# A change to a kernel

A Trainium2 kernel in raw Bass. Each change is traced through the code before it is run; then its result is given, and at the end why.

## The inputs

From the reference program:

~~~python
kernel_name = 'mk_gnn_preln_d2_gnn_r64_05f278'
~~~

The reference program's inputs, by name, type and shape:

~~~text
x: float32 [100000, 64]
src: int32 [50000]
dst: int32 [50000]
edge_type_8: int32 [50000]
L0_gnn_W0: float32 [64, 64]
L0_gnn_b0: float32 [64]
L0_gnn_W1: float32 [64, 64]
L0_gnn_b1: float32 [64]
L0_gnn_W2: float32 [64, 64]
L0_gnn_b2: float32 [64]
L1_gnn_rel_weight: float32 [8, 4, 64, 64]
L1_gnn_attn_vec: float32 [8, 4, 64]
L1_gnn_rel_emb: float32 [8, 64]
~~~

## The kernel

This version passes the check below. Parts that the changes do not touch are left out, as marked.

~~~python
from contextlib import ExitStack
import numpy as np
import concourse.bass as bass
from concourse import mybir
F32 = mybir.dt.float32
BF16 = mybir.dt.bfloat16
I32 = mybir.dt.int32
ALU = mybir.AluOpType
ACT = mybir.ActivationFunctionType
AX = mybir.AxisListType
P = 128
N, E, D, R, H = 100000, 50000, 64, 8, 4
C = 8
EC = -(-E // P)
SC = -(-(EC + 1) // C) * C
assert SC == EC + 1
NCH = SC // C
SLOTS = P * SC
ROWS = SLOTS + N
XW = D + 4
# ... lines 21 to 23 left out
LASTP = (N - (ND - 1) * NB) // DC
assert (ND - 4) % 3 == 0 and LASTP * DC == N - (ND - 1) * NB
OUTSIDE = float(1 << 23)
MW = H * D + 2 * H
# ... lines 28 to 34 stand in the diff
            return ctx.enter_context(nc.sbuf_tensor(name, shape, dt))
        def psum(name, shape, dt=F32):
            return ctx.enter_context(nc.psum_tensor(name, shape, dt))
        def sem(name):
            return ctx.enter_context(nc.semaphore(name))
        def dram(name, shape):
            return nc.dram_tensor(name, shape, F32).ap()
        nodes = dram("nodes", (N, XW))
        xslot = dram("xslot", (SLOTS, XW))
# ... lines 44 to 49 stand in the diff
        ones = sb("ones", [P, P])
        diag = sb("diag", [P, P])
        carrym = sb("carrym", [P, P])
        carryt = sb("carryt", [P, P])
# ... lines 54 to 56 left out
        relw = sb("relw", [P, 4, H * D])
        avblk = sb("avblk", [P, 2 * R * H])
        epsln = sb("epsln", [P, 1])
        srci = sb("srci", [P, SC], I32)
        dsti = sb("dsti", [P, SC], I32)
        eti = sb("eti", [P, SC], I32)
        dnext = sb("dnext", [P, 1], I32)
        slotno = sb("slotno", [P, SC], I32)
# ... lines 65 to 69 left out
        cont = sb("cont", [P, SC])
        ends = sb("ends", [P, SC])
        head = sb("head", [P, SC])
        headend = sb("headend", [P, SC])
# ... lines 74 to 77 left out
        tmp = sb("tmp", [P, SC])
        tmp2 = sb("tmp2", [P, SC])
        slotdata = sb("slotdata", [P, SC, 4])
        idx_dst = sb("idx_dst", [P, SC], I32)
        idx_map = sb("idx_map", [P, SC], I32)
# ... lines 83 to 88 stand in the diff
        rows = sb("rows", [P, 2, C, XW])
        rows64 = rows[:].rearrange("p v c f -> p (v c f)")[:, 0:2 * C * D].rearrange("p (v c f) -> p v c f", v=2, f=D)
        xd = sb("xd", [P, 4, C, XW])
        lns = sb("lns", [P, 2, 2 * C, 1])
# ... lines 93 to 104 left out
        prod = sb("prod", [P, C, MW])
# ... lines 106 to 108 left out
        dense_x.append(prod[:].rearrange("p c f -> p (c f)")[:, 0:DC * XW].rearrange("p (c f) -> p c f", f=XW))
        d1, d2, dx, d3 = (outs[:, n, :, :, :].rearrange("p v c f -> p (v c) f") for n in range(4))
        zbuf = sb("zbuf", [P, C, D])
        scan_g, scan_cont, scan_sum = (prod[:].rearrange("p c f -> p (c f)")[:, n * D * (C + 1):(n + 1) * D * (C + 1)]
# ... lines 113 to 118 left out
        score = sb("score", [P, SC, H])
        dots = sb("dots", [P, 2, SC, H])
        smax = sb("smax", [P, SC, H])
        ex4 = sb("ex4", [P, SC, H])
        edge = sb("edge", [P, H])
# ... lines 124 to 127 left out
        ohT = smax[0:R, :, :].rearrange("p c h -> p (c h)")[:, 0:C * P // 2].bitcast(BF16)
        ohc = smax[:, :, :].rearrange("p c h -> p (c h)")[:, C * P // 2:C * P // 2 + C * R // 2].bitcast(BF16)
        rawsb = hT[:].rearrange("p a b -> p (a b)").rearrange("p (c f) -> p c f", f=H * D)
        sqb = outs[:, 2:4, :, :, :].rearrange("p n v c f -> p (n v c f)").rearrange("p (c f) -> p c f", f=H * D)
# ... lines 132 to 138 stand in the diff
        def part(first, n):
            return scratch[:, first:first + n]
        squares, norms = part(0, 2 * CH + C), part(2 * CH + C, 2 * CH + C)
        tanh_in, tanh_out = part(4 * CH + 2 * C, CH + C), part(5 * CH + 3 * C, CH + C)
        logs = part(6 * CH + 4 * C, 3 * CH)
        ka = [part((9 + n) * CH + 4 * C, CH) for n in range(6)]
        kb = [part((15 + n) * CH + 4 * C, CH) for n in range(8)]
        kc = [part((23 + n) * CH + 4 * C, C) for n in range(4)]
        bank = [psum(f"bank{i}", [P, 512]) for i in range(8)]
        s_const = sem("constants_made")
        s_in = sem("inputs_loaded")
        s_pad = sem("pads_set")
        s_padv = sem("attention_pad_set")
        s_nodes = sem("nodes_copied")
        s_prep = sem("prep_step")
        s_prepdiag = sem("prep_operand_ready")
        s_prepact = sem("prep_sqrt")
        s_preppe = sem("prep_product")
        s_idx = sem("index_arrays_ready")
        s_turn, s_turn_sp, s_turn_dve = sem("pool_turn"), sem("sp_turn"), sem("dve_turn")
        s_idxr = sem("indices_staged")
        s_rows = [sem(f"rows_gathered{s}") for s in range(2)]
        s_xst = [sem(f"xslot_stored{s}") for s in range(2)]
        s_map = [sem(f"map_scattered{s}") for s in range(2)]
        sems_dense = {}
        for name in ("xc1", "sq1", "var1", "std1", "h0", "z", "hT", "b1", "b2", "b3", "o1", "o2", "x1", "xc2", "sq2",
                     "var2", "std2", "o3", "step"):
            sems_dense[name] = sem("dense_" + name)
        s_xd = [sem(f"dense_x_loaded{u}") for u in range(3)]
        s_dst1, s_dst2, s_dst3 = sem("dense_rows1_stored"), sem("dense_rows2_stored"), sem("dense_x1_rows3_stored")
        sems_layer = {}
        for name in ("xc1", "sq1", "var1", "std1", "used", "z", "t_ps", "t", "mm", "relu", "back", "u", "xc2", "sq2",
                     "var2", "std2", "o3", "step", "ready", "tiled", "chain", "head", "head_added", "last", "carry"):
            sems_layer[name] = sem("layer_" + name)
        s_self = [sem(f"self_rows_loaded{s}") for s in range(2)]
        s_ust = [sem(f"slots_stored{s}") for s in range(2)]
        s_map_used = sem("row_numbers_made")
        s_loc = [sem(f"attention_rows_loaded{s}") for s in range(2)]
        s_hst = [sem(f"hsrc_stored{s}") for s in range(2)]
        s_out = [sem(f"out_scattered{s}") for s in range(2)]
        sa = {}
        for name in ("step", "bulk", "chain", "ready", "tiled", "hd", "read", "sq", "ps_t", "t", "dots", "used", "seed", "seed_ps", "bulk_pe",
# ... lines 181 to 190 stand in the diff
            v = t[0:SLOTS, :].rearrange("(p j) f -> p j f", j=SC)
            return v if width is None else v[:, :, 0:width]
        def dense_view(t, first):
            return t[first:first + (ND - 1) * NB, :].rearrange("(k p r) f -> k p r f", p=P, r=DC)
        def dense_last(t, first):
            return t[first + (ND - 1) * NB:first + N, :].rearrange("(p r) f -> p r f", r=DC)
        def dense_at(t, first, k):
            if isinstance(k, int) and k == ND - 1:
                return dense_last(t, first)
            return dense_view(t, first)[bass.ds(k, 1)].rearrange("k p r f -> (k p) r f")
# ... lines 201 to 204 left out
        class Marks:
            def __init__(self, eng, semaphore):
                self.eng, self.semaphore, self.base, self.n = eng, semaphore, 0, 0
            def __call__(self, ins):
                self.n += 1
                ins.then_inc(self.semaphore, 1)
                return self.n
            def wait(self, mark):
                self.eng.wait_ge(self.semaphore, self.base + mark)
            def restart(self, base):
                self.base, self.n = base, 0
        class Steps:
            def __init__(self, eng, semaphore):
                self.eng, self.semaphore, self.base, self.n = eng, semaphore, 0, 0
            def __call__(self, ins):
                self.n += 1
                ins.then_inc(self.semaphore, 1)
# ... lines 222 to 238 left out
        def load_self(sp, L, i, s):
# ... lines 240 to 244 left out
            if L == 0:
                sp.dma_start(selfr[:, s, :, :], slots_view(xslot)[:, bass.ds(t * C, C), :]).then_inc(s_self[s], 16)
            else:
                sp.dma_start(selfr[:, s, :, 0:D], slots_view(table[L])[:, bass.ds(t * C, C), :]).then_inc(s_self[s], 16)
                if L == 2:
                    sp.dma_start(xd[:, s, :, :], slots_view(xslot)[:, bass.ds(t * C, C), :]).then_inc(s_self[s], 16)
        def store_slots(sp, L, i, s):
# ... lines 252 to 256 left out
            else:
                sp.wait_ge(sems_layer["u"], at_turn(L, t) + 1)
                sp.dma_start(slots_view(x1slot)[:, bass.ds(t * C, C), :], ox[:, s, :, :]).then_inc(s_ust[s], 16)
# ... lines 260 to 281 left out
        def attention_sp(sp):
            def load(i, s):
                k = 2 * i + s
                t = (NCH - 1) - k
                if not (isinstance(k, int) and k < 2):
                    sp.wait_ge(sa["chain"], k - 1)
                    sp.sem_inc(s_turn_sp, 1)
                sp.dma_start(selfr[:, s, :, 0:D], slots_view(table[3])[:, bass.ds(t * C, C), :]).then_inc(s_loc[s], 16)
            def store(i, s):
                t = (NCH - 1) - (2 * i + s)
                sp.wait_ge(s_rows[s], (used(4, i, s) + 1) * (16 * C))
                sp.sem_inc(s_turn_sp, 1)
                sp.dma_start(slots_view(hsrc)[:, bass.ds(t * C, C), :], rows64[:, s, :, :]).then_inc(s_hst[s], 16)
# ... lines 295 to 308 left out
            def load_sources(i, s):
                t = 2 * i + s
                if not (isinstance(t, int) and t < 2):
                    sp.wait_ge(sm["sources"], 2 * t - 2)
                    sp.sem_inc(s_turn_sp, 1)
                for half in range(2):
                    sp.dma_start(twice[:, s, :, D * half:D * half + D], slots_view(hsrc)[:, bass.ds(t * C, C), :]) \
                        .then_inc(s_src[s], 16)
            def load_x1(i, s):
                t = 2 * i + s
                if not (isinstance(t, int) and t < 2):
                    sp.wait_ge(sm["o"], t - 1)
                    sp.sem_inc(s_turn_sp, 1)
                sp.dma_start(selfr[:, s, :, 0:D], slots_view(x1slot)[:, bass.ds(t * C, C), :]).then_inc(s_x1[s], 16)
            load_sources(0, 0)
            load_sources(0, 1)
            load_x1(0, 0)
# ... lines 326 to 339 stand in the diff
            def free(i, s):
                if isinstance(i, int) and i == 0:
                    return [(sems_layer["used"], 3 * NCH)]
                return [(sa["used"], 2 * i + s - 1), (sa["ps_t"], 2 * i + s - 1), (s_hst[s], 16 * i)]
# ... lines 344 to 371 stand in the diff
                    pool.wait_ge(s_out[s], i * (16 * C))
                stage(idx_out, k, s)
                pool.wait_ge(sm["o"], k + 1)
                pool.wait_ge(s_idxr, 7 * NCH + k + 1)
                pool.sem_inc(s_turn, 1)
                for c in range(C):
                    pool.indirect_dma_start(out=out[:, :],
# ... lines 379 to 395 stand in the diff
            for s in range(2):
                pool.wait_ge(s_out[s], (NCH // 2 + 1 - s) * 16 * C)
        def score_dve(dve):
            done = Marks(dve, sa["step"])
# ... lines 400 to 402 left out
            dot_parts = h0[:].rearrange("p c f -> p (c f)")[:, 0:2 * C * R * H].rearrange("p (a c r h) -> p a c r h", a=2, r=R, h=H)
            def destinations(i, s, first=False):
# ... lines 405 to 408 left out
                dve.sem_inc(s_turn_dve, 1)
                if first:
# ... lines 411 to 432 left out
            def edges(i, s, ahead=True):
# ... lines 434 to 437 left out
                dve.sem_inc(s_turn_dve, 1)
                m = done(V.tensor_tensor(products, rows64[:, s, :, :], hdb[:], ALU.mult))
                done.wait(m)
                dve.sem_inc(s_turn_dve, 1)
# ... lines 442 to 445 left out
                dve.sem_inc(s_turn_dve, 1)
# ... lines 447 to 455 left out
                dve.sem_inc(sa["read"], 1)
# ... lines 457 to 464 left out
            dve.sem_inc(sa["ready"], 1)
# ... lines 466 to 479 left out
            done.wait(edges(NCH // 2, 0, ahead=False))
# ... lines 481 to 484 left out
            def ready(ins):
                ops[0] += 1
                ins.then_inc(sa["bulk_op"], 1)
# ... lines 488 to 553 left out
        def score_act(act):
# ... lines 555 to 570 left out
            def turn(i, s, ahead=2):
                k = 2 * i + s
                act.wait_ge(s_rows[s], (used(4, i, s) + 1) * (16 * C))
                if not (isinstance(k, int) and k == 0):
                    act.wait_ge(sa["used"], k)
                nc.scalar.activation(lnq[:, 0, 0:C, :], rows64[:, s, :, :], ACT.Square)
                act.wait_ge(sa["hd"], k + 1)
                nc.scalar.activation(lnq[:, 0, C:2 * C, :], hdb[:], ACT.Square).then_inc(sa["sq"], 1)
                act.wait_ge(sa["ps_t"], k + 1)
                nc.scalar.copy(hT[:, 0, :], bank[0][:])
                nc.scalar.copy(hT[:, 1, :], bank[1][:]).then_inc(sa["t"], 1)
                if ahead >= 1:
                    destinations_out(k + 1)
                if ahead >= 2:
                    operands(k + 2)
# ... lines 586 to 603 left out
            act.wait_ge(sa["bulk_op"], 4 + 2 * H + 1)
            nc.scalar.activation(ex4[:, 0:EC, :], score[:, 0:EC, :], ACT.Exp).then_inc(sa["bulk_act"], 1)
        def score_pe(pe):
            def turn(i, s, k):
                pe.wait_ge(s_rows[s], (used(4, i, s) + 1) * (16 * C))
                if not (isinstance(k, int) and k == 0):
                    pe.wait_ge(sa["t"], k)
                for q in range(4):
                    nc.tensor.transpose(bank[0][:, q * P:(q + 1) * P], rows64[:, s, 2 * q:2 * q + 2, :].rearrange("p c f -> p (c f)"), ident[:])
                pe.wait_ge(sa["hd"], k + 1)
                for q in range(4):
                    ins = nc.tensor.transpose(bank[1][:, q * P:(q + 1) * P],
                                              hdb[:, 2 * q:2 * q + 2, :].rearrange("p c f -> p (c f)"), ident[:])
                ins.then_inc(sa["ps_t"], 1)
                pe.wait_ge(sa["t"], k + 1)
                if not (isinstance(k, int) and k == 0):
                    pe.wait_ge(sa["read"], k)
                for a in range(2):
                    for q in range(4):
                        ins = nc.tensor.matmul(bank[2][:, 256 * a + 64 * q:256 * a + 64 * q + 64],
                                               hT[:, a, q * P:(q + 1) * P], avblk[:], start=True, stop=True)
                ins.then_inc(sa["dots"], 1)
# ... lines 626 to 637 left out
        def message_pe(pe):
            def one_hots(t):
# ... lines 640 to 643 left out
                for c in range(C):
                    ins = nc.tensor.transpose(bk[0:R, c * P:(c + 1) * P], ohc[:, c * R:(c + 1) * R], identb[:])
                ins.then_inc(sm["oh_ps"], 1)
            def mask(t, n):
                half, q = n // 4, n % 4
# ... lines 649 to 654 left out
            def sources(i, s):
# ... lines 656 to 659 left out
                for c in range(C):
                    ins = nc.tensor.transpose(bank[c // 4][:, c % 4 * P:(c % 4 + 1) * P], twice[:, s, c, :], ident[:])
                    if c % 4 == 3:
                        ins.then_inc(sm["sources"], 1)
            def chunk(i, s, last_mask=False, last_chunk=False):
                t = 2 * i + s
                for c in range(C):
# ... lines 667 to 669 left out
                    for q in range(4):
                        ins = nc.tensor.matmul(bank[4 + c // 2][:, 256 * (c % 2):256 * (c % 2) + 256],
                                               xm[:, c, q * P:(q + 1) * P], relw[:, q, :], start=(q == 0), stop=(q == 3))
                    if c % 2 == 1:
                        ins.then_inc(sm["raw"], 1)
# ... lines 675 to 693 left out
            chunk(NCH // 2, 0, last_chunk=True)
            pe.wait_ge(sm["chain_end"], 1)
            nc.tensor.matmul(bank[0][:, 0:MW], carrym[:], aggs[0][:, C - 2, :], start=True, stop=True) \
                .then_inc(sm["carry"], 1)
        def message_act(act):
            def one_hots_in(t):
                nc.scalar.copy(ohc.rearrange("p (c r) -> p c r", r=R), onehot[:, bass.ds(t * C, C), :]).then_inc(sm["ohc"], 1)
# ... lines 701 to 703 left out
            def mask_out(t, n):
                half, q = n // 4, n % 4
                if n == 0 and not (isinstance(t, int) and t == 0):
                    act.wait_ge(sm["xm"], t * C)
                act.wait_ge(sm["mask_ps"], MASKS * t + n + 1)
                nc.scalar.copy(masks[:, q, 512 * half:512 * half + 512], bank[2 + n % 2][:]).then_inc(sm["mask"], 1)
            def raw_out(t, m):
                act.wait_ge(sm["raw"], t * 4 + m + 1)
                if m == 0 and not (isinstance(t, int) and t == 0):
                    act.wait_ge(sm["scaled"], t)
# ... lines 714 to 720 stand in the diff
                nc.scalar.activation(norms, squares, ACT.Ln).then_inc(sm["log"], 1)
                act.wait_ge(sm["log"], t + 1)
                nc.scalar.activation(norms, norms, ACT.Exp, scale=0.5).then_inc(sm["norms"], 1)
                if ahead == 2:
                    one_hots_out(t + 2)
                act.wait_ge(sm["tanh_in"], t + 1)
                nc.scalar.activation(tanh_out, tanh_in, ACT.Tanh).then_inc(sm["tanh"], 1)
                nc.scalar.activation(logs[:, CH:2 * CH], logs[:, 0:CH], ACT.Ln, bias=1.0, scale=1.0)
                nc.scalar.activation(logs[:, 2 * CH:3 * CH], logs[:, 0:CH], ACT.Ln, bias=1.0, scale=-1.0) \
                    .then_inc(sm["ln"], 1)
                if ahead == 2:
                    for n in range(4):
                        mask_out(t + 2, n)
                if ahead >= 1:
                    raw_out(t + 1, 0)
                    raw_out(t + 1, 1)
# ... lines 737 to 745 stand in the diff
                    mask_out(t + 2, 6)
                if ahead >= 1:
                    raw_out(t + 1, 3)
                if ahead == 2:
                    mask_out(t + 2, 7)
# ... lines 751 to 762 stand in the diff
                for n in range(6):
                    mask_out(t, n)
                    if t == 1 and n == 3:
                        raw_out(0, 0)
                        raw_out(0, 1)
                if t == 1:
                    raw_out(0, 2)
                mask_out(t, 6)
# ... lines 771 to 786 stand in the diff
                if c % 4 == 0:
                    dve.wait_ge(sm["sources"], 2 * t + c // 4 + 1)
                    dve.wait_ge(sm["mask"], MASKS * t + c + 4)
                if c % 2 == 0 and not (isinstance(t, int) and t == 0):
# ... lines 791 to 794 left out
            def heads(v):
                return v.rearrange("p (c h) -> p c h", h=H)
            def over_features(v):
                return bc(v.rearrange("p (c h k) -> p c h k", h=H, k=1), [P, C, H, D])
            def by_head(buf):
                return buf[:, :, 0:H * D].rearrange("p c (h o) -> p c h o", o=D)
            def factor(t):
                return bc(small[:, 3, bass.ds(t * C, C)].rearrange("p (c k) -> p c k", k=1), [P, C, H])
            V = nc.vector
            sqA, sqC, sqB = squares[:, 0:CH], squares[:, CH:CH + C], squares[:, CH + C:]
            nA, nC, nB = norms[:, 0:CH], norms[:, CH:CH + C], norms[:, CH + C:]
            tA, tC = tanh_in[:, 0:CH], tanh_in[:, CH:CH + C]
            thA, thC = tanh_out[:, 0:CH], tanh_out[:, CH:CH + C]
            def turn(i, s, t, stages="ABC", ahead=True, first=False, last_chunk=False):
                A, B, Cc = ("A" in stages), ("B" in stages), ("C" in stages)
                mine, other = aggs[s], aggs[1 - s]
                if ahead:
                    for c in range(3):
                        masked(t + 1, c)
                if A:
# ... lines 815 to 823 stand in the diff
                if ahead:
                    masked(t + 1, 3)
                if B:
                    done.wait(b1)
                    b1 = done(V.tensor_scalar(kb[0], kb[0], 1e-30, None, ALU.max))
                if ahead:
                    masked(t + 1, 4)
                if B:
                    done.wait(b1)
                    b1 = done(V.reciprocal(kb[1], kb[0]))
                if ahead:
                    masked(t + 1, 5)
                dve.wait_ge(sm["norms"], t + 1)
                if A:
                    a1 = done(V.tensor_tensor(heads(ka[0]), heads(nA), factor(t), ALU.mult))
                if B:
                    done.wait(b1)
                    b1 = done(V.tensor_tensor(kb[2], nB, kb[1], ALU.mult))
                if Cc:
                    ins = V.tensor_scalar(tC, nC, MIN_NORM, CURV ** 0.5, ALU.max, ALU.mult)
                if A:
                    done.wait(a1)
                    ins = V.tensor_scalar(tA, ka[0], MIN_NORM, CURV ** 0.5, ALU.max, ALU.mult)
                if B:
                    done.wait(b1)
                    b1 = done(V.tensor_scalar(kb[2], kb[2], MIN_NORM, None, ALU.max))
                    done.wait(b1)
                    b1 = done(V.reciprocal(kb[3], kb[2]))
                    done.wait(b1)
                    b1 = done(V.tensor_scalar(kb[3], kb[3], MAXNORM, 1.0, ALU.mult, ALU.min))
                    done.wait(b1)
                    b1 = done(V.tensor_tensor(kb[2], kb[2], kb[3], ALU.mult))
                    done.wait(b1)
                    b1 = done(V.tensor_scalar(kb[2], kb[2], CURV ** 0.5, MIN_NORM, ALU.mult, ALU.max))
                    done.wait(b1)
                    ins = V.tensor_scalar(logs[:, 0:CH], kb[2], 1.0 - 1e-5, None, ALU.min)
                ins.then_inc(sm["tanh_in"], 1)
                if ahead:
                    masked(t + 1, 6)
                dve.wait_ge(sm["tanh_in"], t + 1)
                if Cc:
                    c1 = done(V.reciprocal(kc[0], tC))
                if B:
                    b1 = done(V.reciprocal(kb[4], logs[:, 0:CH]))
# ... lines 868 to 870 left out
                dve.wait_ge(sm["tanh"], t + 1)
                if A:
                    ext = ex4[:, bass.ds(t * C, C), :]
                    a1 = done(V.tensor_tensor(ka[0], thA, thA, ALU.mult))
                    a2 = done(V.tensor_tensor(heads(ka[3]), heads(thA), factor(t), ALU.mult))
                if Cc:
                    done.wait(c1)
                    c1 = done(V.tensor_tensor(kc[1], kc[0], thC, ALU.mult))
                if A:
                    done.wait(a1)
                    a1 = done(V.tensor_scalar(ka[0], ka[0], -1.0, 1.0, ALU.mult, ALU.add))
                    V.tensor_copy(prod[:, :, H * D + H:MW], ext)
                    done.wait(a1)
                    a1 = done(V.tensor_scalar(ka[0], ka[0], EPS, None, ALU.add))
# ... lines 885 to 887 left out
                if A:
                    done.wait(a1)
                    a1 = done(V.tensor_tensor(ka[0], ka[0], tA, ALU.mult))
                    done.wait(a1)
                    a1 = done(V.reciprocal(ka[1], ka[0]))
                if Cc:
                    done.wait(c1)
                    c1 = done(V.tensor_tensor(upd, upd, bc(kc[1].rearrange("p (c k) -> p c k", k=1), [P, C, D]), ALU.mult))
                if A:
                    done.wait(a1)
                    a1 = done(V.scalar_tensor_tensor(heads(ka[1]), heads(ka[1]), 2.0, ext, ALU.mult, ALU.mult))
                if Cc:
                    dve.wait_ge(s_x1[s], 16 * i)
                    if not (isinstance(i, int) and i <= 1):
                        dve.wait_ge(s_out[s], (i - 1) * (16 * C))
                    done.wait(c1)
                    V.tensor_tensor(o1[:, s, :, :], upd, selfr[:, s, :, 0:D], ALU.add).then_inc(sm["o"], 1)
                if A:
                    done.wait(a1)
                    a1 = done(V.tensor_tensor(ka[2], ka[1], ka[3], ALU.mult))
                    V.tensor_tensor(prod[:, :, H * D:H * D + H], heads(ka[1]), heads(tA), ALU.mult)
                    done.wait(a1)
                    V.tensor_tensor(by_head(prod), by_head(rawsb), over_features(ka[2]), ALU.mult).then_inc(sm["scaled"], 1)
                if B:
                    dve.wait_ge(sm["ln"], t + 1)
# ... lines 913 to 962 stand in the diff
            turn(0, 1, 1, stages="AB")
            start = done.n
            turn(1, 0, 2)
            per = done.n - start
# ... lines 967 to 973 left out
            turn(NCH // 2, 0, NCH - 1, ahead=False, last_chunk=True)
            turn(NCH // 2, 1, NCH, stages="BC", ahead=False)
            turn(NCH // 2 + 1, 0, NCH + 1, stages="C", ahead=False)
        @block.sync
        def _(sp):
# ... lines 979 to 994 left out
            for l in range(3):
                for half in range(2):
                    q = slice(D * half, D * half + D)
                    sp.dma_start(wblk[q, l, D * half:D * half + D], w[l][:, :]).then_inc(s_in, 16)
                    sp.dma_start(bcol[q, l:l + 1], b[l].rearrange("(f k) -> f k", k=1)).then_inc(s_in, 16)
            def store_c(i, s):
                sp.wait_ge(s_rows[s], (i + 1) * (16 * C))
                sp.dma_start(slots_view(xslot)[:, bass.ds((2 * i + s) * C, C), :], rows[:, s, :, :]).then_inc(s_xst[s], 16)
# ... lines 1003 to 1012 left out
        def _(pool):
# ... lines 1014 to 1029 left out
            def stage(array, t, s):
                nc.gpsimd.tensor_copy(idxr[:, s, :], array[:, bass.ds(t * C, C)]).then_inc(s_idxr, 1)
            def gather(q, i, s, array, table_, width, bound, free, reverse, ring):
# ... lines 1033 to 1040 left out
                pool.sem_inc(s_turn, 1)
                for c in range(C):
                    pool.indirect_dma_start(out=ring[:, s, c, 0:width], out_offset=None, in_=table_[:, :],
                                            in_offset=bass.IndirectOffsetOnAxis(ap=idxr[:, s, c:c + 1], axis=0),
                                            bounds_check=bound, oob_is_err=False).then_inc(s_rows[s], 16)
# ... lines 1046 to 1058 left out
            def scatter_map(i, s):
# ... lines 1060 to 1063 left out
                nc.gpsimd.tensor_copy(datar[:, s, :, :], slotdata[:, bass.ds(k * C, C), :]).then_inc(s_idxr, 1)
                pool.wait_ge(s_idxr, NCH + 2 * k + 2)
                pool.sem_inc(s_turn, 1)
                for c in range(C):
                    pool.indirect_dma_start(out=nodes.rearrange("n (a b) -> (n a) b", b=4),
                                            out_offset=bass.IndirectOffsetOnAxis(ap=idxr[:, s, c:c + 1], axis=0),
                                            in_=datar[:, s, c, :], in_offset=None,
                                            bounds_check=N * (XW // 4) - 1, oob_is_err=False).then_inc(s_map[s], 16)
# ... lines 1072 to 1100 left out
        def layer_dve(dve, L):
# ... lines 1102 to 1116 left out
            def norm_second(i, s):
# ... lines 1118 to 1122 left out
                V.tensor_reduce(lnv[:, 0, :, 0], lnq[:, 0, :, :], AX.X, ALU.add).then_inc(sl["var1"], 1)
# ... lines 1124 to 1126 left out
                V.tensor_copy(row_of_src[:, cols], tmp[:, 0:C]).then_inc(s_map_used, 1)
# ... lines 1128 to 1143 left out
            def running_sum(i, s, last_chunk=False):
# ... lines 1145 to 1147 left out
                if not (isinstance(n, int) and n == 0):
                    dve.wait_ge(sl["head"], n)
                V.tensor_tensor_scan(scan_sum, scan_cont, scan_g, 0.0, ALU.mult, ALU.add).then_inc(sl["chain"], 1)
                dve.wait_ge(sl["chain"], n + 1)
                if last_chunk:
                    V.tensor_copy(last[:], sums[:, :, C - 1]).then_inc(sl["last"], 1)
                    dve.wait_ge(sl["carry"], L + 1)
# ... lines 1155 to 1158 left out
            def layer_input(i, s):
# ... lines 1160 to 1168 left out
                if L > 0:
                    dve.sem_inc(sl["used"], 1)
# ... lines 1171 to 1198 left out
            def turn(i, s, before=True, after=True):
                behind, ahead = (i + s - 1, 1 - s), (i + s, 1 - s)
                if L == 0:
                    if after:
                        norm_first(*ahead)
                    running_sum(i, s, last_chunk=not after)
                    layer_input(i, s)
                    if after:
                        norm_second(*ahead)
                    if before:
                        rows_first(*behind)
                    if after:
                        norm_third(*ahead)
                else:
                    running_sum(i, s, last_chunk=not after)
                    layer_input(i, s)
                    if L == 2 and not (isinstance(i, int) and i == 0):
                        rows_second(i - 1, s)
                    if before:
                        rows_first(*behind)
# ... lines 1219 to 1318 left out
        def _(dve):
# ... lines 1320 to 1322 left out
            def half(buf, a):
# ... lines 1324 to 1345 left out
            def turn(i, u, before=True, here=True, after=True):
                if before:
                    if not (isinstance(i, int) and i < 2):
                        dve.wait_ge(s_dst3, (i - 1) * 32)
                    for a in range(2):
                        dve.wait_ge(sd["b3"], 2 * i - 1 + a)
                        nc.vector.tensor_tensor(half(dx, a), from_bank(6 + a), half(dense_x[(u + 2) % 3], a)[:, :, 0:D],
                                                ALU.add).then_inc(sd["x1"], 1)
                    dve.wait_ge(sd["x1"], 2 * i)
                    link(nc.vector.tensor_reduce(lns[:, 1, :, 0], dx, AX.X, ALU.add))
                    nc.vector.scalar_tensor_tensor(lnc[:, 1, :, :], bc(lns[:, 1, :, :], [P, DC, D]), -1.0 / D, dx,
                                                   ALU.mult, ALU.add).then_inc(sd["xc2"], 1)
                if after:
                    normalised_in(i + 1, (u + 1) % 3)
                if before:
                    dve.wait_ge(sd["sq2"], i)
                    nc.vector.tensor_reduce(lnv[:, 1, :, 0], lnq[:, 1, :, :], AX.X, ALU.add).then_inc(sd["var2"], 1)
                if after:
                    variance_in(i + 1)
                if here:
                    if not (isinstance(i, int) and i == 0):
                        dve.wait_ge(s_dst1, i * 16)
                    for a in range(2):
                        dve.wait_ge(sd["b1"], 2 * i + a + 1)
                        nc.vector.tensor_copy(half(d1, a), from_bank(2 + a)).then_inc(sd["o1"], 1)
                if before:
                    dve.wait_ge(sd["std2"], i)
                    link(nc.vector.reciprocal(lnr[:, 1, :, 0], lnd[:, 1, :, 0]))
                    nc.vector.scalar_tensor_tensor(d3, lnc[:, 1, :, :], 0.0, bc(lnr[:, 1, :, :], [P, DC, D]),
                                                   ALU.max, ALU.mult).then_inc(sd["o3"], 1)
                if after:
                    hidden_in(i + 1)
# ... lines 1378 to 1401 left out
        def _(act):
# ... lines 1403 to 1432 left out
            def turn(i, u, before=True, here=True, after=True, loads=True):
                if here:
                    for m in range(4):
                        hidden(i, m)
                if before:
                    squares_of(i - 1, 1)
                    store(i - 1, dx, out, 0, s_dst3)
                if loads:
                    load(i + 2, (u + 2) % 3)
                if here:
                    hidden(i, 4)
                if after:
                    squares_of(i + 1, 0)
                if before:
                    deviation_of(i - 1, 1)
                if here:
                    hidden(i, 5)
                if after:
                    deviation_of(i + 1, 0)
                if here:
                    act.wait_ge(sd["o1"], 2 * i + 2)
                    store(i, d1, table[1], SLOTS, s_dst1)
                    hidden(i, 6)
                    rows2(i, 0)
                    hidden(i, 7)
                    rows2(i, 1)
                if before:
                    act.wait_ge(sd["o3"], i)
                    store(i - 1, d3, table[3], SLOTS, s_dst3)
                if here:
                    act.wait_ge(sd["o2"], 2 * i + 2)
                    store(i, d2, table[2], SLOTS, s_dst2)
# ... lines 1465 to 1478 left out
            for L in range(3):
                def operands(i, s):
# ... lines 1481 to 1487 left out
                    ins = nc.scalar.copy(cont_in[:, :, 1:], flags)
                    if L > 0:
                        act.wait_ge(s_rows[s], (used(1 + L, i, s) + 1) * (16 * C))
                        ins = nc.scalar.copy(g_in[:, :, 1:].rearrange("p f c -> p c f"), rows[:, s, :, 0:D])
                    ins.then_inc(sl["tiled"], 1)
                def head_part(t):
# ... lines 1494 to 1497 left out
                    for c in range(C):
                        ins = nc.scalar.activation(agghead[:, c, :], sums[:, :, 1 + c], ACT.Copy,
# ... lines 1500 to 1548 left out
        def _(pe):
# ... lines 1550 to 1556 left out
            def transposes(bank_, source):
                for q in range(4):
                    ins = nc.tensor.transpose(bank_[:, q * P:(q + 1) * P], source(q), ident[:])
# ... lines 1560 to 1582 left out
            for L in range(3):
                def layer_b(t, first_chunk=False, last_chunk=False):
                    n = at_turn(L, t)
                    def add_heads():
                        pe.wait_ge(sl["head"], n + 1)
                        for c in range(C):
                            ins = nc.tensor.matmul(bank[6][:, 0:D], ident[:], agghead[:, c, :],
# ... lines 1590 to 1634 left out
~~~

## The check

Each version is built for the chip and then run in the instruction-level simulator with its race detector on. The run must end, and the outputs must be finite and agree with the reference within bounds. A version can fail by a data race, a semaphore race, a deadlock, NaN or inf, wrong values, a read of memory that it has not written, or a refusal by the build. The simulator fills memory that was never written with NaN and refuses most reads of bytes that still belong to an earlier tile.

## Change 1, to the kernel above

~~~diff
--- before.py
+++ after.py
@@ -28,7 +28,6 @@
 CURV, MIN_NORM, EPS = 0.01, 1e-10, 1e-6
 MAXNORM = (1.0 - 1e-5) / 0.1
 SQ_FLOOR = 1e-19
-HEADSTEPS = 8
 def build(nc, x, src, dst, etype, w, b, rel_weight, attn_vec, out):
     with ExitStack() as ctx:
         def sb(name, shape, dt=F32):
@@ -44,6 +43,7 @@
         table = [None, dram("table1", (ROWS, D)), dram("table2", (ROWS, D)), dram("table3", (ROWS, D))]
         x1slot = dram("x1slot", (SLOTS, D))
         hsrc = dram("hsrc", (SLOTS, D))
+        msums = dram("msums", (SLOTS, MW))
         ident = sb("ident", [P, P])
         identb = sb("identb", [P, P], BF16)
         below = sb("below", [P, P])
@@ -83,6 +83,7 @@
         idx_out = sb("idx_out", [P, SC], I32)
         row_of_src = sb("row_of_src", [P, SC], I32)
         headsum = sb("headsum", [P, MW])
+        idx_head = sb("idx_head", [P, 1], I32)
         hpart = sb("hpart", [P, MW])
         idxr = sb("idxr", [P, 2, C], I32)
         datar = sb("datar", [P, 2, C, 4])
@@ -132,7 +133,7 @@
         sqa = lnq[:].rearrange("p v c f -> p (v c f)").rearrange("p (c f) -> p c f", f=H * D)
         aggs = [xd[:].rearrange("p v c f -> p (v c f)")[:, 0:C * MW].rearrange("p (c f) -> p c f", f=MW),
                 small[:].rearrange("p n c -> p (n c)")[:, 4 * SC:4 * SC + C * MW].rearrange("p (c f) -> p c f", f=MW)]
-        headpart = rows[:].rearrange("p v c f -> p (v c f)")[:, 0:C // 2 * MW].rearrange("p (c f) -> p c f", f=MW)
+        sum_before = rows[:].rearrange("p v c f -> p (v c f)")[:, 0:MW]
         upd, updsq = lnc[:, 0, 0:C, :], lnc[:, 1, 0:C, :]
         scratch = score[:].rearrange("p c h -> p (c h)")
         CH = C * H
@@ -181,10 +182,12 @@
                      "bulk_op", "bulk_act", "bulk_ln"):
             sa[name] = sem("score_" + name)
         s_src = [sem(f"message_sources_loaded{s}") for s in range(2)]
+        s_sums = [sem(f"message_sums_stored{s}") for s in range(2)]
+        s_headsum = sem("head_sums_gathered")
         s_x1 = [sem(f"message_x1_loaded{s}") for s in range(2)]
         sm = {}
         for name in ("step", "ohc", "oh_ps", "oh", "mask_ps", "mask", "sources", "xm", "raw", "rawsb", "squares", "log",
-                     "norms", "tanh_in", "tanh", "ln", "scaled", "agg", "aggsq", "upd", "updsq", "head", "headstep",
+                     "norms", "tanh_in", "tanh", "ln", "scaled", "agg", "aggsq", "upd", "updsq", "sum", "idx_head",
                      "o", "chain_end", "carry"):
             sm[name] = sem("msg_" + name)
         def slots_view(t, width=None):
@@ -326,14 +329,28 @@
             load_x1(0, 1)
             load_sources(1, 0)
             load_sources(1, 1)
+            def store_sums(i, s, n=C):
+                t = 2 * i + s
+                if n == C:
+                    sp.wait_ge(sm["agg"], t + 1)
+                else:
+                    sp.wait_ge(sm["chain_end"], 1)
+                sp.sem_inc(s_turn_sp, 1)
+                sp.dma_start(slots_view(msums)[:, bass.ds(t * C, n), :], aggs[s][:, 0:n, :]).then_inc(s_sums[s], 16)
+            store_sums(0, 0)
+            store_sums(0, 1)
             with sp.Fori(1, NCH // 2 - 1) as i:
                 for s in range(2):
                     load_x1(i, s)
                     load_sources(i + 1, s)
+                    store_sums(i, s)
             load_x1(NCH // 2 - 1, 0)
             load_sources(NCH // 2, 0)
+            store_sums(NCH // 2 - 1, 0)
             load_x1(NCH // 2 - 1, 1)
+            store_sums(NCH // 2 - 1, 1)
             load_x1(NCH // 2, 0)
+            store_sums(NCH // 2, 0, n=C - 1)
         def attention_pool(pool, gather_pass, stage):
             for s in range(2):
                 pool.wait_ge(s_ust[s], dmas(2, NCH // 2 + 1 - s, s))
@@ -344,28 +361,29 @@
             gather_pass(4, row_of_src, table[3], D, ROWS - 1, free, reverse=True, ring=rows64)
             for s in range(2):
                 pool.wait_ge(s_rows[s], used(5, 0, s) * (16 * C))
-            def head_parts(t, s, m=C):
-                if m == C:
-                    pool.wait_ge(sm["agg"], t + 1)
-                else:
-                    pool.wait_ge(sm["chain_end"], 1)
+            def running_sums(i, s, first=False, n=C):
+                t = 2 * i + s
+                pool.wait_ge(sm["scaled"], t + 1)
+                if not (isinstance(i, int) and i == 0):
+                    pool.wait_ge(s_sums[s], 16 * i)
                 pool.sem_inc(s_turn, 1)
-                for half in range(2):
-                    n = min(C // 2, m - half * C // 2)
-                    count = HEADSTEPS * t + half * HEADSTEPS // 2
-                    def then(ins, k):
-                        ins.then_inc(sm["headstep"], 1)
-                        pool.wait_ge(sm["headstep"], count + k)
-                        pool.sem_inc(s_turn, 1)
-                    hb = headend[:, bass.ds(t * C + half * (C // 2), n)].rearrange("p (c k) -> p c k", k=1)
-                    then(nc.gpsimd.tensor_tensor(headpart[:, 0:n, :], aggs[s][:, half * (C // 2):half * (C // 2) + n, :],
-                                                 hb.broadcast_to([P, n, MW]), ALU.mult), 1)
-                    then(nc.gpsimd.tensor_tensor(headpart[:, 0:n - 2, :], headpart[:, 0:n - 2, :], headpart[:, 2:n, :],
-                                                 ALU.add), 2)
-                    then(nc.gpsimd.tensor_tensor(headpart[:, 0, :], headpart[:, 0, :], headpart[:, 1, :], ALU.add), 3)
-                    ins = nc.gpsimd.tensor_tensor(headsum[:], headsum[:], headpart[:, 0, :], ALU.add)
-                    then(ins, 4)
-                nc.gpsimd.sem_inc(sm["head"], 1)
+                for c in range(n):
+                    if c == 0 and first:
+                        ins = nc.gpsimd.tensor_copy(aggs[s][:, 0, :], prod[:, 0, :])
+                    else:
+                        before = sum_before if c == 0 else aggs[s][:, c - 1, :]
+                        ins = nc.gpsimd.scalar_tensor_tensor(aggs[s][:, c, :], before, cont[:, bass.ds(t * C + c, 1)],
+                                                             prod[:, c, :], ALU.mult, ALU.add)
+                    if c < n - 1:
+                        ins.then_inc(sm["sum"], 1)
+                        pool.wait_ge(sm["sum"], C * t + c + 1)
+                if n < C:
+                    ins.then_inc(sm["chain_end"], 1)
+                    return
+                ins.then_inc(sm["agg"], 1)
+                pool.wait_ge(sm["agg"], t + 1)
+                nc.gpsimd.tensor_copy(sum_before, aggs[s][:, C - 1, :]).then_inc(sm["sum"], 1)
+                pool.wait_ge(sm["sum"], C * t + C)
             def scatter(i, s):
                 k = 2 * i + s
                 if not (isinstance(i, int) and i == 0):
@@ -379,17 +397,23 @@
                                             out_offset=bass.IndirectOffsetOnAxis(ap=idxr[:, s, c:c + 1], axis=0),
                                             in_=o1[:, s, c, :], in_offset=None, bounds_check=N - 1,
                                             oob_is_err=False).then_inc(s_out[s], 16)
-            head_parts(0, 0)
-            head_parts(1, 1)
-            head_parts(2, 0)
+            running_sums(0, 0, first=True)
+            running_sums(0, 1)
+            running_sums(1, 0)
             scatter(0, 0)
-            head_parts(3, 1)
+            running_sums(1, 1)
             scatter(0, 1)
             with pool.Fori(2, NCH // 2) as i:
                 for s in range(2):
-                    head_parts(2 * i + s, s)
+                    running_sums(i, s)
                     scatter(i - 1, s)
-            head_parts(NCH - 1, 0, m=C - 1)
+            running_sums(NCH // 2, 0, n=C - 1)
+            for s in range(2):
+                pool.wait_ge(s_sums[s], 16 * (NCH // 2 + 1 - s))
+            pool.wait_ge(sm["idx_head"], 1)
+            pool.indirect_dma_start(out=headsum[:], out_offset=None, in_=msums[:, :],
+                                    in_offset=bass.IndirectOffsetOnAxis(ap=idx_head[:, 0:1], axis=0),
+                                    bounds_check=SLOTS - 1, oob_is_err=False).then_inc(s_headsum, 16)
             scatter(NCH // 2 - 1, 0)
             scatter(NCH // 2 - 1, 1)
             scatter(NCH // 2, 0)
@@ -714,7 +738,7 @@
                 bk = bank[4 + m][:].rearrange("p (c f) -> p c f", f=H * D)
                 nc.scalar.activation(sqb[:, 2 * m:2 * m + 2, :], bk, ACT.Square)
                 nc.scalar.copy(rawsb[:, 2 * m:2 * m + 2, :], bk).then_inc(sm["rawsb"], 1)
-            def turn(t, stages="AB", ahead=2):
+            def turn(s, t, stages="AB", ahead=2):
                 if ahead == 2:
                     one_hots_in(t + 2)
                 act.wait_ge(sm["squares"], t + 1)
@@ -737,9 +761,6 @@
                 if ahead == 2:
                     mask_out(t + 2, 4)
                     mask_out(t + 2, 5)
-                if "A" in stages:
-                    act.wait_ge(sm["agg"], t + 1)
-                    nc.scalar.activation(sqa, aggs_now(t)[:, :, 0:H * D], ACT.Square).then_inc(sm["aggsq"], 1)
                 if ahead >= 1:
                     raw_out(t + 1, 2)
                 if ahead == 2:
@@ -751,12 +772,9 @@
                 if "B" in stages:
                     act.wait_ge(sm["upd"], t)
                     nc.scalar.activation(updsq, upd, ACT.Square).then_inc(sm["updsq"], 1)
-            slot = [0]
-            def aggs_now(t):
-                return aggs[slot[0]]
-            def turn_in(s, t, **how):
-                slot[0] = s
-                turn(t, **how)
+                if "A" in stages:
+                    act.wait_ge(sm["agg"], t + 1)
+                    nc.scalar.activation(sqa, aggs[s][:, :, 0:H * D], ACT.Square).then_inc(sm["aggsq"], 1)
             for t in range(2):
                 one_hots_in(t)
                 one_hots_out(t)
@@ -771,16 +789,16 @@
                 if t == 1:
                     raw_out(0, 3)
                 mask_out(t, 7)
-            turn_in(0, 0, stages="A")
-            turn_in(1, 1)
+            turn(0, 0, stages="A")
+            turn(1, 1)
             with act.Fori(1, NCH // 2 - 1) as i:
-                turn_in(0, 2 * i)
-                turn_in(1, 2 * i + 1)
-            turn_in(0, NCH - 3)
-            turn_in(1, NCH - 2, ahead=1)
-            turn_in(0, NCH - 1, ahead=0)
-            turn_in(1, NCH, stages="B", ahead=0)
-            turn_in(0, NCH + 1, stages="", ahead=0)
+                turn(0, 2 * i)
+                turn(1, 2 * i + 1)
+            turn(0, NCH - 3)
+            turn(1, NCH - 2, ahead=1)
+            turn(0, NCH - 1, ahead=0)
+            turn(1, NCH, stages="B", ahead=0)
+            turn(0, NCH + 1, stages="", ahead=0)
         def message_dve(dve):
             done = Marks(dve, sm["step"])
             def masked(t, c):
@@ -815,9 +833,21 @@
                     dve.wait_ge(sm["rawsb"], t * 4 + 4)
                     m = done(V.tensor_reduce(ka[0], sqb.rearrange("p c (h o) -> p (c h) o", o=D), AX.X, ALU.add))
                     done.wait(m)
-                    V.tensor_scalar(sqA, ka[0], SQ_FLOOR, None, ALU.max).then_inc(sm["squares"], 1)
-                else:
-                    dve.sem_inc(sm["squares"], 1)
+                    a1 = done(V.tensor_scalar(sqA, ka[0], SQ_FLOOR, None, ALU.max))
+                if B:
+                    dve.wait_ge(sm["aggsq"], t)
+                    m = done(V.tensor_reduce(ka[4], sqa.rearrange("p c (h o) -> p (c h) o", o=D), AX.X, ALU.add))
+                if Cc:
+                    dve.wait_ge(sm["updsq"], t - 1)
+                    c1 = done(V.tensor_reduce(kc[2], updsq, AX.X, ALU.add))
+                if B:
+                    done.wait(m)
+                    a1 = done(V.tensor_scalar(sqB, ka[4], SQ_FLOOR, None, ALU.max))
+                if Cc:
+                    done.wait(c1)
+                    a1 = done(V.tensor_scalar(sqC, kc[2], SQ_FLOOR, None, ALU.max))
+                done.wait(a1)
+                dve.sem_inc(sm["squares"], 1)
                 if B:
                     wsum, esum = other[:, :, H * D:H * D + H], other[:, :, H * D + H:MW]
                     b1 = done(V.scalar_tensor_tensor(heads(kb[0]), esum, EPS, wsum, ALU.mult, ALU.add))
@@ -913,50 +943,29 @@
                     b1 = done(V.tensor_tensor(kb[6], logs[:, CH:2 * CH], logs[:, 2 * CH:3 * CH], ALU.subtract))
                     done.wait(b1)
                     b1 = done(V.scalar_tensor_tensor(kb[6], kb[6], 0.5 / H, kb[4], ALU.mult, ALU.mult))
-                if A:
-                    dve.wait_ge(sm["scaled"], t + 1)
-                    n = C - 1 if last_chunk else C
-                    for c in range(n):
-                        if c == 0 and first:
-                            ins = V.tensor_copy(mine[:, 0, :], prod[:, 0, :])
-                        else:
-                            before = other[:, C - 1, :] if c == 0 else mine[:, c - 1, :]
-                            ins = V.scalar_tensor_tensor(mine[:, c, :], before, cont[:, bass.ds(t * C + c, 1)], prod[:, c, :],
-                                                         ALU.mult, ALU.add)
-                        if c < n - 1:
-                            done.wait(done(ins))
-                    if last_chunk:
-                        ins.then_inc(sm["chain_end"], 1)
-                        dve.wait_ge(sm["carry"], 1)
-                        dve.wait_ge(sm["head"], NCH)
-                        V.tensor_tensor(mine[:, C - 1, :], headsum[:], bank[0][:, 0:MW], ALU.add).then_inc(sm["agg"], 1)
-                    else:
-                        ins.then_inc(sm["agg"], 1)
+                if A and last_chunk:
+                    dve.wait_ge(sm["carry"], 1)
+                    dve.wait_ge(s_headsum, 16)
+                    V.tensor_tensor(mine[:, C - 1, :], headsum[:], bank[0][:, 0:MW], ALU.add).then_inc(sm["agg"], 1)
                 if B:
                     done.wait(b1)
-                    dve.wait_ge(sm["head"], t)
+                    if not (isinstance(t, int) and t == NCH):
+                        dve.wait_ge(s_sums[1 - s], 16 * (i + s))
+                        dve.wait_ge(sm["sum"], C * t)
                     b1 = done(V.tensor_tensor(by_head(other), by_head(other), over_features(kb[6]), ALU.mult))
                     done.wait(b1)
                     V.tensor_reduce(upd, other[:, :, 0:H * D].rearrange("p c (h o) -> p c o h", o=D), AX.X, ALU.add) \
                         .then_inc(sm["upd"], 1)
-                if A:
-                    dve.wait_ge(sm["aggsq"], t + 1)
-                    a1 = done(V.tensor_reduce(ka[4], sqa.rearrange("p c (h o) -> p (c h) o", o=D), AX.X, ALU.add))
-                if B:
-                    dve.wait_ge(sm["updsq"], t)
-                    b1 = done(V.tensor_reduce(kc[2], updsq, AX.X, ALU.add))
-                if A:
-                    done.wait(a1)
-                    a1 = done(V.tensor_scalar(sqB, ka[4], SQ_FLOOR, None, ALU.max))
-                if B:
-                    done.wait(b1)
-                    b1 = done(V.tensor_scalar(sqC, kc[2], SQ_FLOOR, None, ALU.max))
-                if A or B:
-                    done.wait(b1 if B else a1)
             V.memset(squares, 1.0)
             V.memset(tanh_in, 1.0)
             V.memset(logs, 0.5)
-            done.wait(done(V.memset(headsum[:], 0.0)))
+            m = done(V.tensor_tensor(tmp[:], headend[:], slotdata[:, :, 0], ALU.mult))
+            done.wait(m)
+            m = done(V.tensor_reduce(tmp2[:, 0:1], tmp[:], AX.X, ALU.add))
+            done.wait(m)
+            m = done(V.tensor_scalar(tmp2[:, 1:2], tmp2[:, 0:1], -1.0, 0.0, ALU.add, ALU.max))
+            done.wait(m)
+            V.tensor_copy(idx_head[:], tmp2[:, 1:2]).then_inc(sm["idx_head"], 1)
             for c in range(C):
                 masked(0, c)
             turn(0, 0, 0, stages="A", first=True)
~~~

### Trace

1. Hunks in order.
 - `HEADSTEPS` goes.
 - DRAM `msums` (SLOTS, MW) and SBUF `idx_head` [P,1] I32 arrive.
 - `headpart` gives way to `sum_before`, the first MW floats of `rows`.
 - Semaphores `s_sums[2]`, `s_headsum`, `sum`, `idx_head` arrive; `head`, `headstep` go.
 - SP gains `store_sums`.
 - Pool swaps `head_parts` for `running_sums`, plus one indirect gather into `headsum`.
 - ScalarE moves the `sqa` square to the turn's end and passes `s` directly.
 - VectorE moves the B and C square sums to the next turn's start, loses the chain, gains waits in B, and builds `idx_head` instead of clearing `headsum`.

2. Space and names. `idx_head` is 4 bytes per partition before padding; `sum_before` needs MW = 528 floats where `headpart` covered 4*528, so it stays within the same alias. A net three semaphores are added; the printed names come to well under 256. No printed line still uses `sm["head"]`, `headstep` or `aggs_now`.

3. Counting `sum`. For n = 8, c = 0..6 increments seven times, and the copy to `sum_before` makes eight. Chunk 0 ends at 8, chunk 1 at 16, chunk t at 8t+8. The in-chain wait `C * t + c + 1` is 1..7 for chunk 0 and 9..15 for chunk 1. In turn t, VectorE waits for `C * t`, which is the end of chunk t-1. The last chunk adds six and puts `chain_end` on its seventh operation. Only Pool increments `sum`, and each increment is awaited before the next. No wait can be met by a wrong increment.

4. Pool to Pool order. The Trainium skill's GPSIMD page says consecutive Pool instructions are no barrier between cores and that dependent ones may need a completion wait. Each link has `pool.wait_ge(sm["sum"], ...)`; the eighth is covered by the wait on `agg`, the copy by `C * t + C`. The removed `s_turn` increments stood beside the removed `headstep` waits, and no printed wait depends on their count. Operands are SBUF only, so GpSimd's lack of a PSUM path does not matter. The `[P,1]` scalar is `cont`, fp32. The VectorE code used the same operand form; whether the builder accepts `scalar_tensor_tensor` on Pool is not printed, and the Trainium skill does not say.

5. Can VectorE overwrite `prod` while Pool still reads it? `prod` for chunk t+1 is written in turn t+1 after the new top wait `dve.wait_ge(sm["aggsq"], t)`, there `aggsq` >= t+1. That square follows ScalarE's wait `agg` >= t+1, which Pool raises at the end of chunk t. Turn 1 is "AB", so it has the wait too; turns NCH and NCH+1 write no `prod`. In the other direction, Pool waits `scaled` >= t+1, placed on the last `prod` write of the strict-FIFO VectorE queue.

6. Can Pool overwrite `aggs[s]` at chunk t while chunk t-2 is in use? There are three readers on other engines.
 - SP: Pool waits `s_sums[s]` >= 16*i, the i-th store of that slot. For chunk 2 this is 16, which is store (0,0).
 - ScalarE: `aggsq` >= t-1 was awaited in VectorE turn t-1.
 - VectorE's in-place product and reduction in turn t-1: `upd` reaches t-1, ScalarE squares it, and VectorE turn t waits `updsq` >= t-1 before `scaled`.

 All three precede Pool's writes.

7. VectorE changes `other` in place in turn t. Store wait: turn (0,1) wants `s_sums[0]` >= 16; turn (1,0) wants `s_sums[1]` >= 16; turn (1,1) wants `s_sums[0]` >= 32. Each is the store of chunk t-1. The `sum` wait covers Pool's carry copy, and the `aggsq` wait covers ScalarE. Turn NCH skips both waits. Does the partial store of chunk NCH-1 still run then? Pool awaits `16 * (NCH // 2 + 1 - s)` on both slots before the head gather, and VectorE waits `s_headsum` before finishing that chunk. The skip is closed.

8. Moved square sums. Turn t reads `sqa` of chunk t-1 after `aggsq` >= t and `updsq` after `updsq` >= t-1. ScalarE rewrites `sqa` only after `agg` >= t+1, which needs `scaled` from that same VectorE turn, later than the read. It rewrites `updsq` only after `upd` >= t, also later. `done.wait(a1)` precedes the increment of `squares`, and the Marks count covers earlier stages. Stage C alone sets `a1` too.

9. Deadlock through ScalarE? Turn t needs `squares` t+1, which rests on `aggsq` t and `updsq` t-1 from the previous ScalarE turn. Its tail then waits for `upd` t and `agg` t+1, both reachable: VectorE's B needs `ln`, raised earlier in ScalarE's turn, and the store of chunk t-1. Pool's chunk t needs `scaled` only from VectorE. At t = 0 there is no B, and at t = 1 `upd` is 1.

10. Deadlock through SP or Pool? Before storing chunk t, SP waits `o` >= t-1, raised in VectorE turn t, and `sources` of chunk t. `load_sources(t+2)` is issued ahead of store t, so `masked(t+2)` in turn t+1 is fed. Pool runs sums t, then scatter t-2, whose `o` rises in turn t before `scaled`. At the end, Pool's chunk NCH-1 raises `chain_end`; SP stores seven columns, PE makes `carry`, and Pool gathers. VectorE's last addition then raises `agg` to NCH. The chain has no cycle.

11. Head gather. Does it equal the old `headsum`? Formerly it was the sum of running sums times `headend`; the row selected by `headend` is the same running sum. `idx_head` is sum(`headend*slotdata[:,:,0]`) - 1, floored at 0. How `slotdata` column 0 and `headend` are filled is left out. A partition with no `headend` gets row 0, not zero. Row 0 is stored and finite; whether that partition's last slot is discarded depends on unprinted `idx_out` lines. Numbers to 50,000 odd are exact in fp32. `idx_head` is awaited, stores are awaited by semaphore as DMA ordering demands, and the gather fills all of `headsum`, so the lost memset leaves no hole.

12. Forecast: no fault is established. The riskiest new access is Pool reading `prod` and writing `aggs` beside VectorE and SP; it should be closed by the top `aggsq` wait and `s_sums`. The remaining doubt lies in the index value from unprinted lines and in the Pool instruction's acceptance. A pass is expected.

Verdict before the run: it passes the check (chance of passing: 76 in 100).

### Result

The version was refused by the build.

~~~text
ValueError: I-1733: Engine Pool is invalid for TensorScalarPtr instruction. Must be DVE. A scalar_tensor_tensor runs only on the Vector engine (DVE), and the compiler refuses the program. Use nc.vector.scalar_tensor_tensor
  line 1021, in build: @block.gpsimd
  line 1108, in _: attention_pool(pool, gather_pass, stage)
  line 400, in attention_pool: running_sums(0, 0, first=True)
  line 375, in running_sums: ins = nc.gpsimd.scalar_tensor_tensor(aggs[s][:, c, :], before, cont[:, bass.ds(t * C + c, 1)],
~~~

## Trying a fix

The build reached `running_sums(0, 0, first=True)` and stopped at `nc.gpsimd.scalar_tensor_tensor`: the message calls it a TensorScalarPtr instruction, which Pool may not run and DVE must. For `c == 0` that call makes a `tensor_copy`; at `c == 1` it emits the refused form, with `cont[:, bass.ds(t * C + c, 1)]` as pointer scalar. The change set this off by moving VectorE's chain to Pool with its fused instruction unaltered. Step 4 of the trace doubted the instruction but did not settle it. Following the message's advice would send the chain back to VectorE and undo the change. A repair has to supply the multiply and the add in a form Pool takes. The removed `head_parts` used `nc.gpsimd.tensor_tensor` with a broadcast operand, in place too. The product then needs its own wait before the add.

~~~diff
--- before.py
+++ after.py
@@ -188,5 +188,5 @@
         sm = {}
         for name in ("step", "ohc", "oh_ps", "oh", "mask_ps", "mask", "sources", "xm", "raw", "rawsb", "squares", "log",
-                     "norms", "tanh_in", "tanh", "ln", "scaled", "agg", "aggsq", "upd", "updsq", "sum", "idx_head",
+                     "norms", "tanh_in", "tanh", "ln", "scaled", "agg", "aggsq", "upd", "updsq", "sum", "kept", "idx_head",
                      "o", "chain_end", "carry"):
             sm[name] = sem("msg_" + name)
@@ -373,6 +373,8 @@
                     else:
                         before = sum_before if c == 0 else aggs[s][:, c - 1, :]
-                        ins = nc.gpsimd.scalar_tensor_tensor(aggs[s][:, c, :], before, cont[:, bass.ds(t * C + c, 1)],
-                                                             prod[:, c, :], ALU.mult, ALU.add)
+                        keep = cont[:, bass.ds(t * C + c, 1)].broadcast_to([P, MW])
+                        nc.gpsimd.tensor_tensor(aggs[s][:, c, :], before, keep, ALU.mult).then_inc(sm["kept"], 1)
+                        pool.wait_ge(sm["kept"], C * t + c)
+                        ins = nc.gpsimd.tensor_tensor(aggs[s][:, c, :], aggs[s][:, c, :], prod[:, c, :], ALU.add)
                     if c < n - 1:
                         ins.then_inc(sm["sum"], 1)
~~~

Both halves are now `tensor_tensor`, a form Pool ran before. `kept` counts 7 in chunk 0, whose first column is a copy, and 8 in each later full chunk, so the product of column c brings it to `C * t + c`. Counts of `sum`, `agg` and `chain_end` stay. One semaphore is added. The risks are the two-dimensional broadcast, and faults that the refusal hid: the head index from left-out lines, or an ordering now first exercised. Chance of passing: 73 in 100.

The patched version passed the check.

The run confirms that Pool accepts the two `tensor_tensor` operations, the `[P, MW]` broadcast and the `kept` counts, and that the moved chain then passes; the patched version was not run on a chip. For the check the patch cures the fault and keeps the change whole, at the price of a second instruction and a wait per column. The semaphore and the split were run only together, so the run does not show that the wait between product and add is needed.

## Why change 1 failed

The rule that decides the case is the builder's, and it comes from the message: this fused instruction kind belongs to the Vector engine, whatever its operands. Before the change the chain stood on VectorE as `V.scalar_tensor_tensor(mine[:, c, :], before, ...)`, and Pool's part was `head_parts`, written with `tensor_tensor` alone.

On a chip. The build refuses this version, so no program exists and nothing reaches a chip.

The trace in hindsight. Step 4 stood on the failing line and left it open, and step 12 then forecast a pass. The unproved assumption was that an operation legal on VectorE is legal on Pool.

The printed code pointed the other way. Every other printed `scalar_tensor_tensor` is issued through `V` or `nc.vector`. The removed `head_parts` applied its per-slot flag as a broadcast tensor, `hb.broadcast_to([P, n, MW])`. That did not prove the refusal, but it showed that the new Pool instruction had no precedent in the printed code and should have cost far more of the chance.

Step 2 also miscounted. `MW = H * D + 2 * H` is 4*64 + 8 = 264, not 528, and the old alias needed 4*264 = 1056 floats. The alias conclusion still holds. The refused version never ran, so the ordering argued in the other steps was first exercised by the patched version, where the check found no fault in it.

To carry over. When a change moves a loop from VectorE to GpSimd, check that the builder takes each instruction kind on Pool; a kind that Pool already issues in the kernel has a precedent, and one that it does not issue is open until it is built. A `scalar_tensor_tensor` must stay on VectorE or be replaced by operations that Pool takes; here two `tensor_tensor` operations with a broadcast flag and a semaphore wait between them passed.
